# A change to a kernel

A Trainium2 kernel in raw Bass. Each change is traced through the code before it is run; then its result is given, and at the end why.

## The inputs

From the reference program:

~~~python
kernel_name = 'mk_metaformer_d2_conv_nchw256_r2_dd0124'
~~~

The reference program's inputs, by name, type and shape:

~~~text
x: float32 [4, 128, 32, 32]
L0_conv_offset_w: float32 [27, 128, 3, 3]
L0_conv_offset_b: float32 [27]
L0_conv_dcn_w: float32 [128, 128, 3, 3]
L0_ffn_attention_mask: float32 [8, 1, 1, 2048]
L0_ffn_wr: float32 [128, 1]
L0_ffn_br: float32 [1]
L0_ffn_w1: float32 [128, 512]
L0_ffn_b1: float32 [512]
L0_ffn_w2: float32 [512, 128]
L0_ffn_b2: float32 [128]
L1_conv_weight: float32 [128, 128, 3, 3]
L1_ffn_W_gat: float32 [128, 16]
L1_ffn_att_src: float32 [4, 4]
L1_ffn_att_dst: float32 [4, 4]
L1_ffn_b_gat: float32 [16]
L1_ffn_ln_gamma: float32 [16]
L1_ffn_ln_beta: float32 [16]
L1_ffn_W1: float32 [4, 128, 256]
L1_ffn_b1: float32 [4, 256]
L1_ffn_W2: float32 [4, 256, 128]
L1_ffn_b2: float32 [4, 128]
L1_ffn_edge_index: int32 [2, 524288]
~~~

## The kernel

This version passes the check below. Parts that the changes do not touch are left out, as marked.

~~~python
from collections import namedtuple
from contextlib import ExitStack
import numpy as np
import concourse.bass as bass
from concourse import mybir
F32 = mybir.dt.float32
BF16 = mybir.dt.bfloat16
I32 = mybir.dt.int32
ALU = mybir.AluOpType
ACT = mybir.ActivationFunctionType
AX_X = mybir.AxisListType.X
P = 128
IMGS = 4
SIDE = 32
POS = SIDE * SIDE
NODES = IMGS * POS
CHUNK = 512
CHUNKS = NODES // CHUNK
# ... lines 19 to 21 left out
SRC_T = POS // P
# ... lines 23 to 25 left out
LEAD = 3
# ... lines 27 to 35 left out
ECOLS = EDGES // P
FIRST = 32
KEPT1 = ECOLS // FIRST * 8
# ... lines 39 to 50 left out
KEY_PART = 1024
# ... lines 52 to 56 left out
EXPERTS = 4
HE = HEADS * EXPERTS
ROW = HE + HEADS
# ... lines 60 to 65 stand in the diff
        def sb(name, shape, dt=F32):
            return ctx.enter_context(nc.sbuf_tensor(name, shape, dt))
        def sem(name):
            return ctx.enter_context(nc.semaphore(name))
        banks = ctx.enter_context(nc.psum_tensor("banks", [P, 8, CHUNK], F32))
        ps = [banks[:, i, :] for i in range(8)]
        bank_of = lambda i, p=slice(0, P): banks[p, bass.ds(i, 1), :].rearrange("p o c -> p (o c)")
        X = sb("X", [P, CHUNKS, CHUNK])
        T = sb("T", [P, CHUNKS, CHUNK])
        wide_buf = sb("wide_buf", [P, SRC_T * TAPS * P + 4 * GROUP * CHUNK])
        scratch = wide_buf[:, 0:SRC_T * TAPS * P]
        RW = scratch[:, 0:NODES].rearrange("p (i c) -> p i c", c=CHUNK)
        YF = scratch[:, NODES:2 * NODES].rearrange("p (i c) -> p i c", c=CHUNK)
        XP = sb("XP", [P, IMGS, PAD, PAD])
        sq = sb("sq", [P, 2, CHUNK])
# ... lines 81 to 93 left out
        w_dcn = taps_w[:, 0:TAPS * P]
        shared = sb("shared", [P, 4096])
        split = lambda t: t.bitcast(BF16).rearrange("p (i c) -> p i c", c=CHUNK)
        HATS = [split(shared[:, 0:2048]), split(shared[:, 2048:4096])]
        sel = sb("sel", [P, 3 * TAPS, P], BF16)
        zero_b = sb("zero_b", [P, CHUNK], BF16)
        ident_b = sb("ident_b", [P, P], BF16)
# ... lines 101 to 104 left out
        YT = scratch[:, :].rearrange("p (t k) -> p t k", t=SRC_T)
        ten_flat = wide_buf[:, SRC_T * TAPS * P:]
        TEN = ten_flat.rearrange("p (a b c) -> p a b c", a=4, b=GROUP)
# ... lines 108 to 111 left out
        own_img = own_rows[:, LEAD * SIDE:LEAD * SIDE + POS]
        hat_x = small[:, 0:1024].rearrange("p (h c) -> p h c", h=2)
        near_w = [ten_flat[:, b * 2 * CHUNK:(b + 1) * 2 * CHUNK].rearrange("p (v c) -> p v c", v=2) for b in range(RING)]
# ... lines 115 to 133 left out
        code_i = TEN[:, 2:4, :, :].rearrange("p a b c -> p (a b c)").bitcast(I32)
# ... lines 135 to 140 left out
        def hat_space(t):
            hats, rest = (t[:, o:o + SRC_T * TAPS * WIN].rearrange("p (a r) -> p a r", r=WIN) for o in (0, 576))
            xs, x_rest = (t[:, o:o + SRC_T * TAPS].rearrange("p (t k) -> p t k", k=TAPS) for o in (1152, 1224))
            cols = [t[:, o:o + 1024].bitcast(BF16).rearrange("p (t k) -> p t k", k=2 * P) for o in (1296, 2320)]
            return hats, rest, xs, x_rest, cols
# ... lines 146 to 156 left out
        rest_n = sb("rest_n", [P, BATCH * P // ECOLS])
        counts_max = sb("counts_max", [P, 2])
        num = sb("num", [P, 11], I32)
# ... lines 160 to 173 stand in the diff
        table_d = nc.dram_tensor("table_d", (NODES, ROW), F32, kind="Internal").ap()
        w_gat = sb("w_gat", [P, HE])
        att = sb("att", [P, 2, HE])
# ... lines 177 to 196 left out
        spread_v = [[t[:, 0:GROUP * HIS * ROW].rearrange("p (k f) -> p k f", k=GROUP) for t in ts]
                    for ts in ((generic, T[:, :, :].rearrange("p i c -> p (i c)")), (small, pads))]
        m_w1 = pads[:, 2048:3072].rearrange("p (e h) -> p e h", e=EXPERTS)
        m_b1 = sb("m_b1", [P, EXPERTS, 2])
        m_w2 = pads[:, 3072:4096].rearrange("p (e k d) -> p e k d", e=EXPERTS, k=2)
# ... lines 202 to 207 left out
        mid = pads[:, 0:4 * CHUNK].rearrange("p (a b c) -> p a b c", a=2, b=2)
        y_exp = [scratch[:, 0:NODES], scratch[:, NODES:2 * NODES],
                 TEN[:, 0:2, :, :].rearrange("p a b c -> p (a b c)"), TEN[:, 2:4, :, :].rearrange("p a b c -> p (a b c)")]
        y_exp = [y.rearrange("p (i c) -> p i c", c=CHUNK) for y in y_exp]
        def image(t):
            return t[:, :, :].rearrange("p (n h) c -> p n (h c)", n=IMGS)
        x_in, wa_in, wb_in = sem("x_in"), sem("wa_in"), sem("wb_in")
        made = sem("made")
        padded = sem("padded")
        def layer_norm(tag, e):
            return LayerNorm(e, *(sem(f"{tag}_{n}") for n in LayerNorm._fields[1:]))
        ln0, ln1, ln2, ln3 = (layer_norm(f"ln{i}", e) for i, e in enumerate((0, 1, 0, 1)))
        off_ready, off_out, off_turned, offs_ready, prep_chain = (sem(f"off_{n}") for n in ("ready", "out", "turned", "offs", "chain"))
        hats_ready, rows_turned, rows_done, sel_made, far_sel, reps_made = (sem(n) for n in (
            "hats_ready", "rows_turned", "rows_done", "sel_made", "far_sel", "reps_made"))
        x_bc, y_bc, w_done, own_zero = (sem(n) for n in ("x_bc", "y_bc", "w_done", "own_zero"))
        bc_ready, ax_done, rx_done, txm_done = sem("bc_ready"), sem("ax_done"), sem("rx_done"), sem("txm_done")
        abs_done, relu_done, ten_done, main_done = sem("abs_done"), sem("relu_done"), sem("ten_done"), sem("main_done")
        own_ready = sem("own_ready")
        yt_ready, yt_done, res1 = sem("yt_ready"), sem("yt_done"), sem("res1")
        wrb_done = sem("wrb_done")
        rw_ready, rw_done, diag_done, col_done = sem("rw_ready"), sem("rw_done"), sem("diag_done"), sem("col_done")
        cmp_part, cmp_done, rank_ready, kept_done = sem("cmp_part"), sem("cmp_done"), sem("rank_ready"), sem("kept_done")
        h_ready, gelu_done, y_ready, yf_done = sem("h_ready"), sem("gelu_done"), sem("y_ready"), sem("yf_done")
        fin_a, fin_b, res2 = sem("fin_a"), sem("fin_b"), sem("res2")
        cv_ready, res3 = sem("cv_ready"), sem("res3")
        stored = sem("stored")
        passed = sem("passed")
        edges_first, edges_in, wc_in, wd_in = sem("edges_first"), sem("edges_in"), sem("wc_in"), sem("wd_in")
        k_front, k_tests, k_gens, e_step, e_chain, counted, reduced, made2 = sem("k_front"), sem("k_tests"), sem("k_gens"), sem("e_step"), sem("e_chain"), sem("counted"), sem("reduced"), sem("made2")
        left_known, left_coded, left_added, piece_made, piece_added = (sem(n) for n in (
            "left_known", "left_coded", "left_added", "piece_made", "piece_added"))
        batches_known, batch_ready, turned, turned_out, batch_known = (sem(n) for n in (
# ... lines 241 to 247 stand in the diff
        key1_in, idx1_ready, rows1_in, max1_done, m1_chain = (sem(n) for n in (
            "key1_in", "idx1_ready", "rows1_in", "max1_done", "m1_chain"))
        key2_in, idx2_ready, rows2_in, got2, exp2, spread2, summed2, m2_chain = (sem(n) for n in (
            "key2_in", "idx2_ready", "rows2_in", "got2", "exp2", "spread2", "summed2", "m2_chain"))
        rows1_b, rows2_b, used2, vals_ready, spread2_b, kept_chain, m3_chain, pair_chain, summed2_b = (sem(n) for n in (
            "rows1_b", "rows2_b", "used2", "vals_ready", "spread2_b", "kept_chain", "m3_chain", "pair_chain", "summed2_b"))
        f_exp, f_ask = sem("f_exp"), sem("f_ask")
        mid_ready, mid_done, my_ready, my_done = sem("mid_ready"), sem("mid_done"), sem("my_ready"), sem("my_done")
        gates_known, gates_ready, gated, gated_b, res4 = (sem(n) for n in ("gates_known", "gates_ready", "gated", "gated_b", "res4"))
        def spread(engine, half, g):
            ks = slice(GROUP * g, GROUP * (g + 1))
            return engine.tensor_tensor(spread_v[g][half].rearrange("p k (t f) -> p k t f", f=ROW),
                                        oh[half][:, ks, :].unsqueeze(3).to_broadcast([P, GROUP, HIS, ROW]),
                                        vals2[:, half, ks, :].unsqueeze(2).to_broadcast([P, GROUP, HIS, ROW]), ALU.mult)
# ... lines 262 to 272 left out
        tap_blocks = (slice(0, BLOCK_A), slice(BLOCK_A, TAPS))
        block_of = lambda k: 0 if k < BLOCK_A else 1
        def x_at(cols, p):
            return cols[:, :, X_AT:X_AT + 3 * TAPS].rearrange("p t (k s) -> p t k s", s=3)[:, :, :, p]
        def y_at(cols, taps, p):
            first = 0 if taps.start == 0 else P
            k = taps.stop - taps.start
            return cols[:, :, first:first + 3 * WIN * k].rearrange("p t (k s r) -> p t k s r", k=k, s=3)[:, :, :, p, :]
# ... lines 281 to 283 left out
        def _(sp):
            for n in range(IMGS):
                sp.dma_start(image(X)[:, n, :], a["x"][n].rearrange("c h w -> c (h w)")).then_inc(x_in, 16)
            for landed, cols in ((edges_first, slice(0, KEY_PART)), (edges_in, slice(KEY_PART, ECOLS))):
                sp.dma_start(src_i[:, cols], a["edges"][0].rearrange("(p c) -> p c", p=P)[:, cols]).then_inc(landed, 16)
                sp.dma_start(dst_i[:, cols], a["edges"][1].rearrange("(p c) -> p c", p=P)[:, cols]).then_inc(landed, 16)
            sp.dma_start(w_dcn[:, :], a["w_dcn"]).then_inc(wb_in, 16)
# ... lines 291 to 354 left out
        def _(pool):
# ... lines 356 to 372 left out
            nc.gpsimd.memset(zero_b[:, :], 0.0).then_inc(made, 1)
# ... lines 374 to 376 left out
            nc.gpsimd.tensor_copy(ident_b[:, :], ident[:, :]).then_inc(made, 1)
# ... lines 378 to 385 left out
            nc.gpsimd.tensor_copy(lane_b[:, :], lane[:, :]).then_inc(made2, 1)
# ... lines 387 to 406 left out
            x_rows = sel[:, 2 * TAPS:, :]
            for s in range(3):
                nc.gpsimd.affine_select(out=x_rows, in_=x_rows, compare_op=ALU.not_equal, fill=1.0, base=-X_AT - s,
# ... lines 410 to 416 stand in the diff
            pool.wait_ge(counted, 1)
            nc.gpsimd.partition_all_reduce(counts_max[:, :], counts[:, :], P, bass.bass_isa.ReduceOp.max).then_inc(reduced, 1)
            pool.wait_ge(counted, 2)
# ... lines 420 to 423 left out
            with pool.If(is_far > 0):
# ... lines 425 to 430 left out
                for n in range(IMGS):
                    pool.wait_ge(yt_done, 3 * SRC_T * n + 2)
                    nc.gpsimd.tensor_copy(own_img, image(T)[:, n, :]).then_inc(own_ready, 1)
            with pool.If(is_far < 1):
                nc.gpsimd.memset(own_rows, 0.0).then_inc(own_zero, 1)
                pool.wait_ge(own_zero, 1)
                nc.gpsimd.tensor_copy(own_img, image(T)[:, 0, :]).then_inc(own_ready, 1)
                with pool.Fori(0, IMGS - 1) as n:
                    pool.wait_ge(yt_ready, FILLS * (n + 1))
                    pool.sem_inc(passed, 1)
                    nc.gpsimd.tensor_copy(own_img, image(T)[:, bass.ds(n + 1, 1), :].rearrange("p o c -> p (o c)")).then_inc(own_ready, 1)
# ... lines 442 to 448 stand in the diff
                nc.gpsimd.tensor_tensor(X[:, i, :], X[:, i, :], T[:, i, :], ALU.add).then_inc(fin_b, 1)
            for n in range(IMGS):
                for h in range(2):
# ... lines 452 to 501 left out
        def _(act):
# ... lines 503 to 511 left out
            def key_tests(q):
                cols = bass.ts(q, KEY_PART)
                act.wait_ge(e_step, KEY_STEPS * q + 7)
                act.sem_inc(passed, 1)
                nc.scalar.activation(k_src, src_i[:, cols], ACT.Relu, scale=-float(NODES)).then_inc(k_front, 1)
                act.wait_ge(e_step, KEY_STEPS * q + 8)
                act.sem_inc(passed, 1)
                nc.scalar.activation(k_last, dst_i[:, cols], ACT.Identity, bias=k_bias[:, 0:1], scale=-1.0).then_inc(k_front, 1)
                act.wait_ge(e_step, KEY_STEPS * q + KEY_STEPS)
                act.sem_inc(passed, 1)
                nc.scalar.activation(k_node, dst_i[:, cols], ACT.Abs, bias=k_bias[:, 1:2]).then_inc(k_tests, 1)
# ... lines 523 to 535 left out
            def keep_offsets(n):
# ... lines 537 to 543 left out
                nc.scalar.copy(offs[:, SRC_T * n:SRC_T * (n + 1), 0:2 * TAPS], turned_at[:, :, 0:2 * TAPS]).then_inc(offs_ready, 1)
                nc.scalar.activation(masks[:, SRC_T * n:SRC_T * (n + 1), :], turned_at[:, :, 2 * TAPS:3 * TAPS], ACT.Sigmoid).then_inc(offs_ready, 1)
            def keep_rows(n, m):
                for h in range(2):
                    for b in range(2):
                        act.wait_ge(rows_turned, 4 * m + 2 * h + b + 1)
                        nc.scalar.copy(HATS[b][:, 2 * n + h, :], ps[4 + 2 * h + b][:, :]).then_inc(rows_done, 1)
            for n in range(IMGS):
                keep_offsets(n)
            for n in range(IMGS):
                keep_rows(n, n)
            act.wait_ge(batches_known, 1)
            is_far = act.value_load(num[0:1, N_FAR:N_FAR + 1], min_val=0, max_val=1)
# ... lines 557 to 581 left out
            with act.If(is_far < 1):
# ... lines 583 to 590 left out
                def keep_fills(s, at, free=None):
                    for f, (k, h) in unit_fills(s):
# ... lines 593 to 601 left out
                        nc.scalar.copy(out, tiles.rearrange("p (t c) -> p t c", c=P)).then_inc(yt_done, 1)
# ... lines 603 to 629 left out
            with act.Fori(0, batches) as b:
                act.wait_ge(batch_ready, b + 1)
                for q in range(BATCH // 4):
                    act.wait_ge(turned, b * (BATCH // 4) + q + 2)
                    nc.scalar.activation(routed[:, q * CHUNK:(q + 1) * CHUNK], ps[4 + q % 2][:, :], ACT.Relu,
# ... lines 635 to 670 left out
        def _(dve):
# ... lines 672 to 692 left out
            def chained(s_, first=0, apart=False):
                n = [0]
                def run(ins):
                    n[0] += 1
                    ins.then_inc(s_, 1)
                    dve.wait_ge(s_, first + n[0])
                    if apart:
                        dve.sem_inc(passed, 1)
                return run, n
            def make_keys(q):
                cols = bass.ts(q, KEY_PART)
# ... lines 704 to 706 left out
                run(nc.vector.tensor_scalar(k_lo, dst_i[:, cols], 0.0, float(LAST), ALU.max, ALU.min))
# ... lines 708 to 716 left out
                run(nc.vector.scalar_tensor_tensor(keys[:, cols], k_node, NONE, k_key, ALU.max, ALU.min))
# ... lines 718 to 729 left out
            run, _ = chained(e_chain)
# ... lines 731 to 739 left out
            for cols in near_space[4]:
                run(nc.vector.memset(cols, 0.0))
            def hats(n):
                hat, rest, xs, x_rest, cols = near_space
                cols = cols[n % 2]
# ... lines 745 to 751 left out
                run(nc.vector.tensor_tensor(by_tap(hat), own[:, :, 0:2 * TAPS:2].unsqueeze(3).to_broadcast(full),
                                            y_win[:, :].unsqueeze(1).unsqueeze(1).to_broadcast(full), ALU.subtract))
                nc.vector.tensor_tensor(xs, own[:, :, 1:2 * TAPS:2], x_own[:, :].unsqueeze(1).to_broadcast([P, SRC_T, TAPS]), ALU.add)
                run(nc.vector.scalar_tensor_tensor(hat, hat, -1.0, hat, ALU.mult, ALU.max))
                nc.vector.tensor_scalar(hat, hat, -1.0, 1.0, ALU.mult, ALU.add)
                run(nc.vector.tensor_copy(x_at(cols, 0), xs))
                nc.vector.scalar_tensor_tensor(hat, hat, 0.0, mask.unsqueeze(2).to_broadcast([P, SRC_T * TAPS, WIN]), ALU.max, ALU.mult)
                run(nc.vector.tensor_tensor(x_rest, xs, x_at(cols, 0), ALU.subtract))
                nc.vector.tensor_copy(x_at(cols, 1), x_rest)
                for taps in tap_blocks:
                    last = nc.vector.tensor_copy(y_at(cols, taps, 0), by_tap(hat)[:, :, taps, :])
                run(last)
                nc.vector.tensor_tensor(x_at(cols, 2), x_rest, x_at(cols, 1), ALU.subtract)
                for taps in tap_blocks:
                    last = nc.vector.tensor_tensor(by_tap(rest)[:, :, taps, :], by_tap(hat)[:, :, taps, :], y_at(cols, taps, 0), ALU.subtract)
                run(last)
                for taps in tap_blocks:
                    last = nc.vector.tensor_copy(y_at(cols, taps, 1), by_tap(rest)[:, :, taps, :])
                run(last)
                for taps in tap_blocks:
                    last = nc.vector.tensor_tensor(y_at(cols, taps, 2), by_tap(rest)[:, :, taps, :], y_at(cols, taps, 1), ALU.subtract)
# ... lines 773 to 791 left out
            lefts = dve.value_load(num[0:1, N_LEFT:N_LEFT + 1], min_val=1, max_val=(ECOLS - KEPT1) // 8)
            dve.sem_inc(left_known, 1)
            with dve.Fori(0, lefts) as r:
                step, _ = chained(r_chain, r * 3, True)
                step(nc.vector.max(top8[:, :], keys))
                step(nc.vector.tensor_copy(listed[:, bass.ds(KEPT1 + 8 * r, 8)], top8[:, :]))
# ... lines 798 to 822 stand in the diff
                              (keys[:, FRONT_N:KEPT1].rearrange("p (c k) -> p c k", k=8 - FRONT), by_part[:, :, FRONT:8]),
                              (keys[:, KEPT1:ECOLS], listed[:, KEPT1:ECOLS])):
                run(nc.vector.tensor_scalar(out_, in_, 1.0, 0.0, ALU.add, ALU.max))
# ... lines 826 to 843 left out
            with dve.Fori(0, in_a) as r:
                step, _ = chained(rb_chain, r * 3, True)
# ... lines 846 to 849 left out
            with dve.If(in_b > 0):
                with dve.Fori(0, in_b) as r:
                    step, _ = chained(rb_chain, (in_a + r) * 3, True)
# ... lines 853 to 858 left out
            def weights(n, k, h):
# ... lines 860 to 864 left out
                for g in range(2):
                    b, v = 2 * h + g, 2 * u + g
                    dve.wait_ge(relu_done, v + 1)
                    nc.vector.tensor_tensor(TEN[:, b, :, :], TEN[:, b, :, :],
                                            txm[:, h:h + 1, :].to_broadcast([P, GROUP, CHUNK]), ALU.mult).then_inc(ten_done, 1)
            def one_hot(n, k, h):
# ... lines 871 to 888 stand in the diff
                y_rest = rest.rearrange("p a r -> p (a r)")[:, 0:SRC_T * TAPS].rearrange("p (t k) -> p t k", k=TAPS)
                ys, m_rest = (value.rearrange("p a r -> p (a r)")[:, o:o + SRC_T * TAPS].rearrange("p (t k) -> p t k", k=TAPS) for o in (0, 72))
                for cols in far_cols:
                    run(nc.vector.memset(cols, 0.0))
                for n in range(IMGS):
                    cols = far_cols[n % 2]
# ... lines 895 to 899 left out
                    run(nc.vector.tensor_tensor(xs, own[:, :, 1:2 * TAPS:2], x_own[:, :].unsqueeze(1).to_broadcast([P, SRC_T, TAPS]), ALU.add))
                    for source, left, places in ((ys, y_rest, lambda p: [(taps, y_at(cols, taps, p)[:, :, :, 0]) for taps in tap_blocks]),
                                                 (mask, m_rest, lambda p: [(taps, y_at(cols, taps, p)[:, :, :, 1]) for taps in tap_blocks]),
                                                 (xs, x_rest, lambda p: [(slice(0, TAPS), x_at(cols, p))])):
# ... lines 904 to 912 left out
                dve.wait_ge(rows_done, 8 * IMGS)
                dve.sem_inc(txm_done, 2)
                dve.sem_inc(ten_done, 4)
                dve.sem_inc(yt_done, 2)
                with dve.Fori(0, IMGS) as n:
                    dve.wait_ge(main_done, 4 + 4 * TAPS * n)
                    for q in range(3 * SRC_T):
# ... lines 920 to 926 stand in the diff
                            one_hot(n, k, h)
                    for k in range(PIECES // 2, TAPS):
                        for h in range(2):
# ... lines 930 to 933 left out
            with dve.If(is_far < 1):
                dve.sem_inc(w_done, 2)
                def near_unit(n, s):
# ... lines 937 to 940 left out
                    nc.vector.tensor_tensor(near_w[s % RING], banks[:, 0:2, :],
                                            hat_x[:, h:h + 1, :].to_broadcast([P, 2, CHUNK]), ALU.mult).then_inc(w_done, 1)
                    if s < PIECES:
# ... lines 944 to 950 left out
                    image_sums(n)
                with dve.Fori(0, IMGS) as n:
                    for s in range(2 * TAPS):
# ... lines 954 to 959 stand in the diff
            dve.wait_ge(wb_in, WB_)
            dve.sem_inc(rw_done, 2)
            with dve.Fori(0, IMGS) as n:
# ... lines 963 to 967 left out
            nc.vector.tensor_tensor(YF[:, :, :].rearrange("p a (b c) -> p (a b) c", c=P),
                                    RW[:, :, :].rearrange("p a (b c) -> p (a b) c", c=P),
                                    ident[:, :].unsqueeze(1).to_broadcast([P, TILES, P]), ALU.mult).then_inc(diag_done, 1)
# ... lines 971 to 976 left out
            with dve.Fori(0, IMGS) as n:
                dve.wait_ge(rank_ready, n + 1)
                rows = image(RW)
                for t in range(SRC_T):
                    own = w_col[:, n, t:t + 1]
                    e = (t + 1) * P
                    nc.vector.tensor_scalar(tie[:, :], rows[:, n, e - P:e], own, None, ALU.is_equal).then_inc(cmp_part, 1)
# ... lines 984 to 1008 left out
            with dve.Fori(0, batches) as b:
                run, n = chained(b_chain, b * BATCH_STEPS, True)
                dve.sem_inc(batch_ready, 1)
                for c in range(BATCH // 16):
                    dve.wait_ge(turned_out, b * (BATCH // 4) + 4 * (c + 1) + 2)
                    dve.sem_inc(passed, 1)
                    part = routed[:, c * 4 * CHUNK:(c + 1) * 4 * CHUNK]
# ... lines 1016 to 1059 left out
                def emit(at, part, place=None):
                    step, _ = chained(r2_chain, at * 5, True)
# ... lines 1062 to 1067 left out
                    if place is None:
                        dve.sem_inc(r2_chain, 1)
# ... lines 1070 to 1080 left out
            run, _ = chained(t_chain)
# ... lines 1082 to 1091 left out
            run, _ = chained(t_chain, 2)
# ... lines 1093 to 1161 left out
            step, _ = chained(m1_chain)
# ... lines 1163 to 1283 left out
            run(nc.vector.tensor_tensor(square(1), other, mine, ALU.is_equal))
            run(nc.vector.tensor_tensor(pair[:, 1, :, :], pair[:, 1, :, :],
                                        below[:, :, :].rearrange("p i j -> p (i j)").unsqueeze(1).to_broadcast([P, HIS, EXPERTS * EXPERTS]), ALU.mult))
# ... lines 1287 to 1313 left out
        def _(pe):
            def mm(o, l, r, start, stop, **kw):
                return nc.tensor.matmul(o, l, r, start=start, stop=stop, **kw)
            def norm(ln, res, credit):
                pe.sem_inc(ln.var_ready, 2)
                for i in range(CHUNKS + 2):
                    if i < CHUNKS:
# ... lines 1321 to 1323 left out
                        mm(ps[i % 2][:, :], mean_w[:, :], X[:, i, :], True, True).then_inc(ln.mean_ready, 1)
                    if i >= 2:
                        pe.wait_ge(ln.squared, i - 1)
                        for j in range(CHUNK // P):
                            t = (i - 2) * (CHUNK // P) + j
                            last = mm(ps[2][:, t:t + 1], sq[:, i % 2, j * P:(j + 1) * P], mean_w[:, 0:1], True, True)
                        last.then_inc(ln.var_ready, 1)
                pe.wait_ge(ln.inv_ready, 1)
                for i in range(CHUNKS):
                    pe.wait_ge(ln.normed, i + 1)
                    for j in range(CHUNK // P):
                        t = i * (CHUNK // P) + j
                        last = mm(ps[6 + i % 2][:, j * P:(j + 1) * P], inv[:, t:t + 1].to_broadcast([P, P]), ident[:, :], True, True)
# ... lines 1337 to 1343 left out
            def conv(w, m, done):
                with pe.Fori(0, IMGS) as n:
                    for h in range(2):
                        for k in range(TAPS):
                            dy, dx = divmod(k, 3)
                            last = mm(bank_of(2 * n + h, slice(0, m)), w[:, k, :],
                                      XP[:, n, HROWS * h + dy:HROWS * h + dy + HROWS, dx:dx + SIDE], k == 0, k == TAPS - 1)
                        last.then_inc(done, 1)
            for n in range(IMGS):
                for h in range(2):
                    if n > 0:
                        pe.wait_ge(off_out, 2 * n + h - 1)
                    for k in range(TAPS):
                        dy, dx = divmod(k, 3)
                        last = mm(ps[h][0:32, :], w_off[:, k, :],
# ... lines 1359 to 1368 left out
            def turn_rows(m, cols):
                pe.wait_ge(hats_ready, m + 1 if m < IMGS else m + 2)
                for h in range(2):
                    for b in range(2):
                        if m > 0:
                            pe.wait_ge(rows_done, 4 * (m - 1) + 2 * h + b + 1)
                        for j in range(4):
                            last = mm(ps[4 + 2 * h + b][:, j * P:(j + 1) * P], cols[:, 4 * h + j, b * P:(b + 1) * P], ident_b[:, :], True, True)
                        last.then_inc(rows_turned, 1)
            for n in range(IMGS):
                turn_rows(n, near_space[4][n % 2])
            def broadcast(n, k, h):
                u = (n * TAPS + k) * 2 + h
                pe.wait_ge(abs_done, 2 * u + 2)
                mm(ps[h][:, :], sel[:, k, :], HATS[block_of(k)][:, 2 * n + h, :], True, True)
                pe.wait_ge(ax_done, u + 1)
                mm(ps[2][:, :], sel[:, 2 * TAPS + k, :], HATS[0][:, 2 * n + h, :], True, True)
                pe.wait_ge(txm_done, u + 2)
                mm(ps[3][:, :], sel[:, TAPS + k, :], HATS[block_of(k)][:, 2 * n + h, :], True, True).then_inc(bc_ready, 1)
            def sample(n, k, h):
                u = (n * TAPS + k) * 2 + h
                for g in range(2):
                    v = 2 * u + g
                    pe.wait_ge(ten_done, v + 5)
                    for j in range(GROUP):
                        last = mm(ps[4 + h][:, :], YT[:, GROUP * g + j, k * P:(k + 1) * P], TEN[:, 2 * h + g, j, :], False, False,
                                  skip_group_check=True)
                    last.then_inc(main_done, 1)
# ... lines 1397 to 1418 stand in the diff
                for n in range(IMGS):
                    turn_rows(IMGS + n, far_space[4][n % 2])
                pe.wait_ge(rows_done, 8 * IMGS)
                pe.wait_ge(far_sel, 13)
                pe.sem_inc(main_done, 4)
                with pe.Fori(0, IMGS) as n:
                    broadcast(n, 0, 0)
                    pe.wait_ge(res1, 2 * n + 2)
# ... lines 1427 to 1438 stand in the diff
                        broadcast(n, k, 1)
                        sample(n, k, 0)
                        if 2 * k < PIECES:
# ... lines 1442 to 1445 left out
                        if 2 * k < PIECES:
                            add_piece(n, k, 1)
                pe.nop()
            def near_broadcast(n, s):
                u, (k, h) = n * (2 * TAPS) + s, divmod(s, 2)
                pe.wait_ge(ax_done, u + 1)
                mm(ps[2][:, :], sel[:, 2 * TAPS + k, :], HATS[0][:, 2 * n + h, :], True, True).then_inc(x_bc, 1)
                pe.wait_ge(w_done, u + 2)
                for v in range(2):
                    last = mm(ps[1 - v][:, :], sel[:, 2 * k + v, :], HATS[block_of(k)][:, 2 * n + h, :], True, True)
# ... lines 1456 to 1459 left out
            def make_fills(s, at):
                for f, (k, h) in unit_fills(s):
                    e = (f - 3) % FILLS
                    if not isinstance(at, int) or at + e >= 2:
                        pe.wait_ge(yt_done, at + e - (1 if f else 0))
                    bank = ps[(3, 6)[f % 2]]
                    if h == 2:
                        last = mm(bank[:, 0:3 * P], own_tile(k, SRC_T), w_dcn[:, k * P:(k + 3) * P], True, True)
                    else:
                        for j in range(4):
                            last = mm(bank[:, j * P:(j + 1) * P], own_tile(k, 4 * h + j), w_dcn[:, k * P:(k + 1) * P], True, True)
                    last.then_inc(yt_ready, 1)
            def near_sample(n, s):
                u, (k, h) = n * (2 * TAPS) + s, divmod(s, 2)
                pe.wait_ge(yt_done, FILLS * n + 2 * k + k // 3 + (1 if k % 3 else 0) + 2 + (1 if h and k % 3 == 0 else 0))
                pe.wait_ge(w_done, u + 3)
                w = near_w[s % RING].rearrange("p v (j c) -> p (v j) c", c=P)
                for j in range(5):
# ... lines 1478 to 1481 left out
                    last = mm(ps[4 + h][:, max(j - 1, 0) * P:min(j + 1, 4) * P], tile,
                              w[:, a:z + 1:max(z - a, 1), :], False, False, skip_group_check=True)
                last.then_inc(main_done, 1)
            with pe.If(is_far < 1):
# ... lines 1486 to 1489 left out
                with pe.Fori(0, IMGS) as n:
                    near_broadcast(n, 0)
                    for s in range(2 * TAPS):
                        if s + 1 < 2 * TAPS:
                            near_broadcast(n, s + 1)
                        if s == 0:
# ... lines 1496 to 1503 stand in the diff
                        if 0 < s <= PIECES:
                            add_piece(n, *divmod(s - 1, 2))
# ... lines 1506 to 1509 left out
            with pe.Fori(0, IMGS) as n:
                for h in range(2):
# ... lines 1512 to 1514 left out
                    mm(ps[h][:, :], wr_b[:, :], T[:, i, :], True, True).then_inc(rw_ready, 1)
            with pe.Fori(0, IMGS) as n:
                for h in range(2):
                    i = 2 * n + h
                    for c in range(HID):
                        pe.wait_ge(gelu_done, HID * i + c + 1)
                        mm(ps[4 + c % 2][:, :], f_w1[:, c * P:(c + 1) * P], T[:, i, :], True, True).then_inc(h_ready, 1)
                    pe.wait_ge(gelu_done, HID * (i + 1) + 2)
                    pe.wait_ge(yf_done, i + 1)
                    for c in range(HID):
                        last = mm(ps[6 + h][:, :], f_w2[:, c, :], hid[h][:, c, :], c == 0, c == HID - 1)
# ... lines 1526 to 1528 left out
                for h in range(2):
                    for t in range(SRC_T):
                        last = mm(ps[2 + h][:, :], ones_b[:, :], cmp_b[:, t, h * CHUNK:(h + 1) * CHUNK],
# ... lines 1532 to 1553 left out
            for t in range(TILES):
                i, j = divmod(t, CHUNK // P)
                last = mm(ps[0][:, t * HE:(t + 1) * HE], T[:, i, j * P:(j + 1) * P], w_gat[:, :], True, True)
            last.then_inc(feat_ready, 1)
            def hidden(i, e):
                v = EXPERTS * i + e
                for c in range(2):
                    pe.wait_ge(mid_done, 2 * v + c + 1)
                    mm(ps[2 + c][:, :], m_w1[:, e, c * P:(c + 1) * P], T[:, i, :], True, True).then_inc(mid_ready, 1)
            def expert_out(i, e):
# ... lines 1564 to 1566 left out
                for c in range(2):
                    last = mm(ps[4 + e % 2][:, :], m_w2[:, e, c, :], mid[:, e % 2, c, :], c == 0, c == 1)
# ... lines 1569 to 1579 left out
            for b in range(2):
                mm(ps[b][:, 0:wide_hi], zero_b[:, 0:P], zero_b[:, 0:wide_hi], True, False, skip_group_check=True)
# ... lines 1582 to 1584 left out
            with pe.Fori(0, total) as r:
                for g in range(2):
                    for half in range(2):
                        pe.wait_ge((spread2, spread2_b)[g], 2 * r + half + 1 + 2 * g)
                        for k in range((GROUP, GROUP // 2)[g]):
                            for b in range(2):
                                last = mm(ps[b][:, 0:wide_hi], ident[:, :], spread_v[g][half][:, k, b * wide_hi:(b + 1) * wide_hi],
                                          False, False, skip_group_check=True)
# ... lines 1593 to 1641 left out
~~~

## The check

Each version is built for the chip and then run in the instruction-level simulator with its race detector on. The run must end, and the outputs must be finite and agree with the reference within bounds. A version can fail by a data race, a semaphore race, a deadlock, NaN or inf, wrong values, a read of memory that it has not written, or a refusal by the build. The simulator fills memory that was never written with NaN and refuses most reads of bytes that still belong to an earlier tile.

## Change 1, to the kernel above

~~~diff
--- before.py
+++ after.py
@@ -60,6 +60,7 @@
 HIS = TILES
 PIECE = 16
 PIECES = KEPT1 // PIECE // IMGS
+DIGIT = 64
 LayerNorm = namedtuple("LayerNorm", "eps mean_ready centred squared var_ready std_ready inv_ready spread normed")
 def metaformer_kernel(nc, a, out):
     with ExitStack() as ctx:
@@ -160,14 +161,13 @@
         N_LEFT, N_A, N_B, N_BATCH, N_EA, N_EB, N_BASE, N_ALL, N_FAR, N_KEPT, N_REST = range(11)
         lane = sb("lane", [P, P])
         lane_b = sb("lane_b", [P, P], BF16)
-        lo_b = sb("lo_b", [P, KEPT1], BF16)
-        hi_b = sb("hi_b", [P, KEPT1], BF16)
+        digits = sb("digits", [P, 2, KEPT1], BF16)
         left_i = sb("left_i", [P, 2, 8], I32)
         left_b = sb("left_b", [P, 2, 8], BF16)
         pads = XP[:, :, :, :].rearrange("p n r c -> p (n r c)")
-        oh_lo = pads[:, 0:2048].bitcast(BF16).rearrange("p (h l c) -> p h l c", h=2, l=P)
-        oh_hi = pads[:, 2048:2560].bitcast(BF16).rearrange("p (h l c) -> p h l c", h=2, l=HIS)
-        lane_rep = pads[:, 2560:3584].bitcast(BF16).rearrange("p (l c) -> p l c", c=PIECE)
+        oh_d = pads[:, 0:2048].bitcast(BF16).rearrange("p (h d l c) -> p h d l c", h=2, d=2, l=DIGIT)
+        lane_rep = pads[:, 2048:2560].bitcast(BF16).rearrange("p (l c) -> p l c", c=PIECE)
+        last_sum = pads[0:DIGIT, 2560:2560 + DIGIT]
         to_last = sb("to_last", [P, HIS])
         rounds_d = nc.dram_tensor("rounds_d", (MAX_ROUNDS, P, ROUND), F32, kind="Internal").ap()
         generic_d = nc.dram_tensor("generic_d", (P, MAX_BATCHES * BATCH), F32, kind="Internal").ap()
@@ -241,7 +241,7 @@
             "batches_known", "batch_ready", "turned", "turned_out", "batch_known"))
         batch_in, generic_made, generic_out = sem("batch_in"), sem("generic_made"), sem("generic_out")
         round_ready, round_stored, rounds_known = sem("round_ready"), sem("round_stored"), sem("rounds_known")
-        r2_chain, shares_added = sem("r2_chain"), sem("shares_added")
+        r2_chain, summed_last = sem("r2_chain"), sem("summed_last")
         r_chain, rb_chain, b_chain = sem("r_chain"), sem("rb_chain"), sem("b_chain")
         feat_ready, t_chain, table_ready, table_out, last_in = (sem(n) for n in (
             "feat_ready", "t_chain", "table_ready", "table_out", "last_in"))
@@ -410,7 +410,7 @@
                                         pattern=[[-3, TAPS], [0, P]], channel_multiplier=1).then_inc(sel_made, 1)
                 pool.wait_ge(sel_made, 8 + s)
             pool.wait_ge(off_ready, CHUNKS)
-            nc.gpsimd.tensor_copy(lane_rep, lane_b[:, :].unsqueeze(2).to_broadcast([P, P, PIECE])).then_inc(reps_made, 1)
+            nc.gpsimd.tensor_copy(lane_rep, lane_b[:, 0:DIGIT].unsqueeze(2).to_broadcast([P, DIGIT, PIECE])).then_inc(reps_made, 1)
             pool.wait_ge(hats_ready, IMGS + 1)
             pool.wait_ge(rows_turned, 4 * IMGS)
             nc.gpsimd.memset(generic[:, :], 0.0).then_inc(made2, 1)
@@ -442,7 +442,7 @@
                 pool.wait_ge(own_ready, IMGS)
                 pool.sem_inc(own_ready, 1)
                 pool.nop()
-            pool.wait_ge(piece_added, PIECES * IMGS + 2)
+            pool.wait_ge(summed_last, 1)
             nc.gpsimd.memset(XP[:, :, :, :], 0.0).then_inc(made2, 1)
             for i in range(CHUNKS):
                 pool.wait_ge(ln1.normed, i + 3)
@@ -798,25 +798,23 @@
                 step(nc.vector.match_replace(keys, top8[:, :], keys, NONE))
             code = code_i[:, 0:KEPT1]
             run(nc.vector.tensor_scalar(code, listed[:, 0:KEPT1], -1.0, -1.0, ALU.mult, ALU.add))
-            run(nc.vector.tensor_scalar(code_i[:, KEPT1:2 * KEPT1], code, P - 1, None, ALU.bitwise_and))
-            run(nc.vector.tensor_copy(lo_b[:, :], code_i[:, KEPT1:2 * KEPT1]))
-            run(nc.vector.tensor_scalar(code, code, 7, None, ALU.arith_shift_right))
-            run(nc.vector.tensor_copy(hi_b[:, :], code))
+            run(nc.vector.tensor_scalar(code_i[:, KEPT1:2 * KEPT1], code, DIGIT - 1, None, ALU.bitwise_and))
+            run(nc.vector.tensor_copy(digits[:, 0, :], code_i[:, KEPT1:2 * KEPT1]))
+            run(nc.vector.tensor_scalar(code, code, 6, None, ALU.arith_shift_right))
+            run(nc.vector.tensor_copy(digits[:, 1, :], code))
             with dve.Fori(0, lefts) as r:
                 step, _ = chained(left_coded, r * 7)
                 step(nc.vector.tensor_scalar(left_i[:, 0, :], listed[:, bass.ds(KEPT1 + 8 * r, 8)], -1.0, -1.0, ALU.mult, ALU.add))
-                step(nc.vector.tensor_scalar(left_i[:, 1, :], left_i[:, 0, :], P - 1, None, ALU.bitwise_and))
-                step(nc.vector.tensor_scalar(left_i[:, 0, :], left_i[:, 0, :], 7, None, ALU.arith_shift_right))
-                step(nc.vector.tensor_copy(left_b[:, 0, :], left_i[:, 0, :]))
-                step(nc.vector.tensor_copy(left_b[:, 1, :], left_i[:, 1, :]))
+                step(nc.vector.tensor_scalar(left_i[:, 1, :], left_i[:, 0, :], DIGIT - 1, None, ALU.bitwise_and))
+                step(nc.vector.tensor_scalar(left_i[:, 0, :], left_i[:, 0, :], 6, None, ALU.arith_shift_right))
+                step(nc.vector.tensor_copy(left_b[:, 1, :], left_i[:, 0, :]))
+                step(nc.vector.tensor_copy(left_b[:, 0, :], left_i[:, 1, :]))
                 dve.wait_ge(left_added, r + 1)
                 dve.wait_ge(reps_made, 1)
-                step(nc.vector.tensor_tensor(oh_lo[:, 0, :, 0:8], left_b[:, 1, :].unsqueeze(1).to_broadcast([P, P, 8]),
-                                             lane_rep[:, :, 0:8], ALU.is_equal))
-                step(nc.vector.tensor_tensor(oh_hi[:, 0, :, 0:8], left_b[:, 0, :].unsqueeze(1).to_broadcast([P, HIS, 8]),
-                                             lane_rep[:, 0:HIS, 0:8], ALU.is_equal))
+                for d in range(2):
+                    step(nc.vector.tensor_tensor(oh_d[:, 0, d, :, 0:8], left_b[:, d, :].unsqueeze(1).to_broadcast([P, DIGIT, 8]),
+                                                 lane_rep[:, :, 0:8], ALU.is_equal))
             dve.wait_ge(left_added, lefts + 1)
-            run(nc.vector.tensor_copy(to_last[:, :], ps[7][:, 0:HIS]))
             dve.wait_ge(made2, 7)
             by_part = listed[:, 0:KEPT1].rearrange("p (c k) -> p c k", k=8)
             for out_, in_ in ((keys[:, 0:FRONT_N].rearrange("p (c k) -> p c k", k=FRONT), by_part[:, :, 0:FRONT]),
@@ -871,18 +869,13 @@
                 u = PIECES * n + 2 * k + h
                 dve.wait_ge(piece_added, u + 1)
                 cols = bass.ds(u * PIECE, PIECE)
-                nc.vector.tensor_tensor(oh_lo[:, h, :, :], lo_b[:, cols].unsqueeze(1).to_broadcast([P, P, PIECE]),
-                                        lane_rep, ALU.is_equal)
-                nc.vector.tensor_tensor(oh_hi[:, h, :, :], hi_b[:, cols].unsqueeze(1).to_broadcast([P, HIS, PIECE]),
-                                        lane_rep[:, 0:HIS, :], ALU.is_equal).then_inc(piece_made, 1)
+                nc.vector.tensor_tensor(oh_d[:, h, :, :, :], digits[:, :, cols].unsqueeze(2).to_broadcast([P, 2, DIGIT, PIECE]),
+                                        lane_rep.unsqueeze(1).to_broadcast([P, 2, DIGIT, PIECE]), ALU.is_equal).then_inc(piece_made, 1)
             def image_sums(n):
-                dve.wait_ge(piece_added, PIECES * (n + 1) + 2)
-                nc.vector.tensor_tensor(to_last[:, :], to_last[:, :], ps[7][:, 0:HIS], ALU.add).then_inc(shares_added, 1)
                 for h in range(2):
                     i = 2 * n + h
                     nc.vector.tensor_tensor(X[:, i, :], X[:, i, :], ps[4 + h][:, :], ALU.add).then_inc(res1, 1)
             is_far = dve.value_load(num[0:1, N_FAR:N_FAR + 1], min_val=0, max_val=1)
-            dve.sem_inc(shares_added, 1)
             dve.sem_inc(res1, 2)
             with dve.If(is_far > 0):
                 value, rest, xs, x_rest, far_cols = far_space
@@ -920,7 +913,7 @@
                         t, g = divmod(q, 3)
                         w = min(CHUNK, TAPS * P - g * CHUNK)
                         dve.wait_ge(yt_ready, 3 * SRC_T * n + q + 1)
-                        nc.vector.tensor_copy(YT[:, t, g * CHUNK:g * CHUNK + w], ps[6 + q % 2][:, 0:w]).then_inc(yt_done, 1)
+                        nc.vector.tensor_copy(YT[:, t, g * CHUNK:g * CHUNK + w], ps[6][:, 0:w]).then_inc(yt_done, 1)
                     with dve.Fori(0, PIECES // 2) as k:
                         for h in range(2):
                             weights(n, k, h)
@@ -954,6 +947,13 @@
                         near_unit(n, s)
                 last_sums(IMGS - 1)
                 dve.nop()
+            dve.wait_ge(piece_added, PIECES * IMGS + 2)
+            run(nc.vector.tensor_copy(last_sum, ps[7][DIGIT:P, 0:DIGIT]))
+            run(nc.vector.tensor_tensor(last_sum, last_sum, ps[7][0:DIGIT, 0:DIGIT], ALU.add))
+            for d in range(2):
+                last = nc.vector.tensor_copy(to_last[d * DIGIT:(d + 1) * DIGIT, :], last_sum[:, d:DIGIT:2])
+            run(last)
+            dve.sem_inc(summed_last, 1)
             dve.wait_ge(wb_in, WB_)
             nc.vector.tensor_copy(wr_b[:, :], wr[:, 0:1].to_broadcast([P, P])).then_inc(wrb_done, 1)
             norm(ln1, res1, 2)
@@ -1397,22 +1397,24 @@
             pe.wait_ge(wb_in, WB_)
             pe.wait_ge(rows_done, 4 * IMGS)
             pe.wait_ge(sel_made, 10)
+            def add_column(h, c):
+                side = slice(c % 2 * DIGIT, (c % 2 + 1) * DIGIT)
+                return mm(ps[7][side, 0:DIGIT], oh_d[:, h, 0, :, c], oh_d[:, h, 1, :, c], False, False, skip_group_check=True)
             pe.wait_ge(left_known, 1)
             lefts = pe.value_load(num[0:1, N_LEFT:N_LEFT + 1], min_val=1, max_val=(ECOLS - KEPT1) // 8)
-            mm(ps[7][:, 0:HIS], zero_b[:, 0:P], zero_b[:, 0:HIS], True, False, skip_group_check=True)
+            mm(ps[7][:, 0:DIGIT], zero_b[:, 0:P], zero_b[:, 0:DIGIT], True, False, skip_group_check=True)
             pe.sem_inc(left_added, 1)
             with pe.Fori(0, lefts) as r:
                 pe.wait_ge(left_coded, r * 7 + 7)
                 for c in range(8):
-                    last = mm(ps[7][:, 0:HIS], oh_lo[:, 0, :, c], oh_hi[:, 0, :, c], False, False, skip_group_check=True)
+                    last = add_column(0, c)
                 last.then_inc(left_added, 1)
             pe.wait_ge(batches_known, 1)
             pe.sem_inc(piece_added, 2)
             def add_piece(n, k, h):
                 pe.wait_ge(piece_made, PIECES * n + 2 * k + h + 1)
                 for c in range(PIECE):
-                    last = mm(ps[7][:, 0:HIS], oh_lo[:, h, :, c], oh_hi[:, h, :, c], k + h + c == 0,
-                              2 * k + h == PIECES - 1 and c == PIECE - 1)
+                    last = add_column(h, c)
                 last.then_inc(piece_added, 1)
             is_far = pe.value_load(num[0:1, N_FAR:N_FAR + 1], min_val=0, max_val=1)
             with pe.If(is_far > 0):
@@ -1427,12 +1429,11 @@
                     for h in range(2):
                         mm(ps[4 + h][:, :], zero_b[:, 0:P], zero_b[:, :], True, False, skip_group_check=True)
                     pe.wait_ge(own_ready, n + 1)
-                    pe.wait_ge(shares_added, n + 1)
                     for q in range(3 * SRC_T):
                         t, g = divmod(q, 3)
                         w = min(CHUNK, TAPS * P - g * CHUNK)
-                        pe.wait_ge(yt_done, 3 * SRC_T * n + q + 1)
-                        mm(ps[6 + q % 2][:, 0:w], own_img[:, t * P:(t + 1) * P], w_dcn[:, g * CHUNK:g * CHUNK + w],
+                        pe.wait_ge(yt_done, 3 * SRC_T * n + q + 2)
+                        mm(ps[6][:, 0:w], own_img[:, t * P:(t + 1) * P], w_dcn[:, g * CHUNK:g * CHUNK + w],
                            True, True).then_inc(yt_ready, 1)
                     pe.wait_ge(yt_done, 3 * SRC_T * (n + 1) + 2)
                     for k in range(TAPS):
@@ -1496,8 +1497,6 @@
                             pe.wait_ge(res1, 2 * n + 2)
                             for b in range(2):
                                 mm(ps[4 + b][:, :], zero_b[:, 0:P], zero_b[:, :], True, False, skip_group_check=True)
-                        if s == 1:
-                            pe.wait_ge(shares_added, n + 1)
                         if s == 2 * TAPS - 2:
                             pe.wait_ge(own_ready, n + 2)
                         make_fills(s, FILLS * n + 3)
~~~

### Trace

1. Hunks in order.
 - Constants: `DIGIT = 64`.
 - Buffers: `lo_b`/`hi_b` become `digits` [P,2,KEPT1]. `oh_lo`/`oh_hi` become `oh_d` in pads 0:2048. `lane_rep` is pads 2048:2560. `last_sum` is partitions 0-63, pads 2560:2624.
 - Semaphores: `shares_added` becomes `summed_last`.
 - Pool: `lane_rep` is filled with 64 lanes, and the XP memset waits on `summed_last`.
 - Vector: codes are split at 6 bits, one-hots go into `oh_d`, and the early `to_last` copy from bank 7 is gone. `image_sums` loses its wait and its add. The far copy reads only `ps[6]`. A new final block uses `run`.
 - Tensor: `add_column` alternates partition halves of bank 7 over 64 columns, and pieces no longer restart the group. Far fills use `ps[6]`, and the `shares_added` waits are gone.

2. Do the new views fit? `oh_d` holds 2·2·64·16 = 4096 bf16 = 2048 words. `lane_rep` holds 64·16 = 1024 bf16 = 512 words. `last_sum` takes 64 words after that. The three are disjoint, and all lie inside XP. `digits` is the same size as `lo_b` plus `hi_b`.

3. Is the digit mapping right? HIS = 4096/128 = 32. A node is hi·64 + lo, and also t·128 + p, so p = (hi%2)·64 + lo and t = hi//2. The line `to_last[d * DIGIT:(d + 1) * DIGIT, :], last_sum[:, d:DIGIT:2]` moves columns d, d+2, …, 32 of them, which is exactly that map. In the left loop the high digit goes to `left_b[:, 1, :]` and the low digit to `left_b[:, 0, :]`, matching `digits`. The left steps number 5 + 2 = 7, equal to `r * 7 + 7`.

4. Do the one-hot buffers get overwritten early? Piece u waits for `piece_added >= u + 1`. The Tensor engine adds 2 at the start, so pieces 0..u-2 are finished. For u=0, left reads of half 0 are covered by `left_added, lefts + 1`. For u=2 the wait is 3, so piece 0, the last reader of half 0, is done. The last piece follows the same rule.

5. Are the bank 7 bits right? `mm(ps[7][:, 0:DIGIT], zero_b[:, 0:P], ..., True, False` covers all four quadrants and columns 0:64. The Trainium skill's PSUM page says such a write clears the bank's bits and then sets those of its columns, so later matmuls without the first flag add. The halves start at partitions 0 and 64, whole quadrants and legal column tiles.

6. Who else writes bank 7 between that zero and the final read? On the near path, broadcasts use banks 0-2, fills use 3 and 6, and samples use 4 and 5, so it stays free. On the far path, directly after `pe.If(is_far > 0)`, `turn_rows(IMGS + n, ...)` writes `ps[4 + 2 * h + b]`; with h=b=1 that is `ps[7]`, all 512 columns, with start True. The left sums used to be copied out first by `to_last[:, :], ps[7][:, 0:HIS]`. That copy is removed, and nothing zeroes bank 7 again before `add_column`. The far path therefore adds pieces onto transposed rows: wrong counts. This needs `is_far` = 1.

7. Far fills: the Tensor engine waits for `3 * SRC_T * n + q + 2`, and the Vector engine seeds `yt_done` with 2. For n=0, q=0 the wait is 2 and is met at once. For q=1 it is 3, meaning copy 0 is done. The single bank 6 is safe, also at q=23, which waits 25.

8. `image_sums` read `ps[4 + h]` after a wait on `piece_added`, now removed. Piece PIECES-1 did not guarantee the final samples anyway, so that order has to come from a wait in the callers, whose lines are partly left out. No finding here.

9. The new block: `dve.wait_ge(piece_added, PIECES * IMGS + 2)` counts 2 plus all pieces, which is reachable. The add takes one PSUM input and one SBUF input, both starting at partition 0. `run(last)` follows two copies on the in-order Vector queue. `summed_last` rises only after `run`'s wait, so the Pool memset of XP cannot overtake the reads of `last_sum`.

10. What does `run` wait for? `chained` keeps a Python counter: `n[0] += 1`, `ins.then_inc(s_, 1)`, `dve.wait_ge(s_, first + n[0])`. The counter advances when the code is traced, whether or not the branch executes at run time. The printed rebinding before the block is `run, _ = chained(e_chain)`.

11. Does a run-time branch use the same `run`? Inside `dve.If(is_far > 0)` stand `run(nc.vector.memset(cols, 0.0))` for each of the two `far_cols`, then per image at least `run(nc.vector.tensor_tensor(xs, ...))`. That is at least 2 + 4 = 6 traced increments that execute only when `is_far` is 1.

12. Take `is_far` = 0. Let the chain stand at C before the branches. After tracing the far block the counter is at least C+6, while the semaphore holds C. The new `run(nc.vector.tensor_copy(last_sum, ps[7][DIGIT:P, 0:DIGIT]))` raises the semaphore to C+1 and waits for at least C+7. The Vector engine then stops. `summed_last` never rises, Pool never clears XP, and the next norm never starts.

13. Does anything make up the difference? The printed start of the near branch adds only `dve.sem_inc(w_done, 2)`, and its printed end is `last_sums(IMGS - 1)` and `dve.nop()`. Some lines in both branches are left out, so a rebinding of `run` or a top-up there cannot be excluded. The older code shows no use of this `run` after the branches before `run, _ = chained(t_chain)`, so it had no visible need for a top-up.

14. With `is_far` = 1 the counter matches and the block proceeds, but step 6 spoils the counts.

15. Weighing: the near path should stop at the first new `run`, and the far path should give wrong counts. The inputs' branch is not stated; the near path is the one with the tuned window, so it is the likelier. The forecast is a hang on the Vector engine, with wrong values as the alternative if the far path is taken. A pass would need a left-out line that rebinds or tops up the chain.

Verdict before the run: it deadlocks (chance of passing: 13 in 100).

### Result

The version deadlocked.

~~~text
DeadlockException: Deadlock detected!
simulate(): machine quiescent with 24 timeline(s) still parked — deadlock:
  core 0 I-1355: parked on SemWait { wait: SyncWait { sync_type: semaphore, id: 114, ant_name: Some("ln1_centred"), wait_mode: sem_ge_imm, wait_value: Some(3), wait_reg: None }, receive_overhead_ns: 4 }
  core 0 I-3398: parked on SemWait { wait: SyncWait { sync_type: semaphore, id: 192, ant_name: Some("e_chain"), wait_mode: sem_ge_imm, wait_value: Some(174), wait_reg: None }, receive_overhead_ns: 7 }
  core 0 I-481: parked on SemWait { wait: SyncWait { sync_type: semaphore, id: 213, ant_name: Some("summed_last"), wait_mode: sem_ge_imm, wait_value: Some(1), wait_reg: None }, receive_overhead_ns: 35 }
[cut]
~~~

## Trying a fix

Steps 10 to 12 found it: I-3398 waits for `e_chain` 174, a total including the skipped far increments. I-481 lacks `summed_last`, and I-1355 lacks `ln1_centred`. The block needs a count rising on both paths; `summed_last` can serve. Step 6's bank 7 overwrite needs another bank.

~~~diff
--- before.py
+++ after.py
@@ -72,4 +72,5 @@
         ps = [banks[:, i, :] for i in range(8)]
         bank_of = lambda i, p=slice(0, P): banks[p, bass.ds(i, 1), :].rearrange("p o c -> p (o c)")
+        row_bank = lambda m, h, b: ps[3 if m >= IMGS and h + b == 2 else 4 + 2 * h + b]
         X = sb("X", [P, CHUNKS, CHUNK])
         T = sb("T", [P, CHUNKS, CHUNK])
@@ -443,5 +444,5 @@
                 pool.sem_inc(own_ready, 1)
                 pool.nop()
-            pool.wait_ge(summed_last, 1)
+            pool.wait_ge(summed_last, 3)
             nc.gpsimd.memset(XP[:, :, :, :], 0.0).then_inc(made2, 1)
             for i in range(CHUNKS):
@@ -548,5 +549,5 @@
                     for b in range(2):
                         act.wait_ge(rows_turned, 4 * m + 2 * h + b + 1)
-                        nc.scalar.copy(HATS[b][:, 2 * n + h, :], ps[4 + 2 * h + b][:, :]).then_inc(rows_done, 1)
+                        nc.scalar.copy(HATS[b][:, 2 * n + h, :], row_bank(m, h, b)[:, :]).then_inc(rows_done, 1)
             for n in range(IMGS):
                 keep_offsets(n)
@@ -949,10 +950,10 @@
                 dve.nop()
             dve.wait_ge(piece_added, PIECES * IMGS + 2)
-            run(nc.vector.tensor_copy(last_sum, ps[7][DIGIT:P, 0:DIGIT]))
-            run(nc.vector.tensor_tensor(last_sum, last_sum, ps[7][0:DIGIT, 0:DIGIT], ALU.add))
+            fold, _ = chained(summed_last)
+            fold(nc.vector.tensor_copy(last_sum, ps[7][DIGIT:P, 0:DIGIT]))
+            fold(nc.vector.tensor_tensor(last_sum, last_sum, ps[7][0:DIGIT, 0:DIGIT], ALU.add))
             for d in range(2):
                 last = nc.vector.tensor_copy(to_last[d * DIGIT:(d + 1) * DIGIT, :], last_sum[:, d:DIGIT:2])
-            run(last)
-            dve.sem_inc(summed_last, 1)
+            fold(last)
             dve.wait_ge(wb_in, WB_)
             nc.vector.tensor_copy(wr_b[:, :], wr[:, 0:1].to_broadcast([P, P])).then_inc(wrb_done, 1)
@@ -1374,5 +1375,5 @@
                             pe.wait_ge(rows_done, 4 * (m - 1) + 2 * h + b + 1)
                         for j in range(4):
-                            last = mm(ps[4 + 2 * h + b][:, j * P:(j + 1) * P], cols[:, 4 * h + j, b * P:(b + 1) * P], ident_b[:, :], True, True)
+                            last = mm(row_bank(m, h, b)[:, j * P:(j + 1) * P], cols[:, 4 * h + j, b * P:(b + 1) * P], ident_b[:, :], True, True)
                         last.then_inc(rows_turned, 1)
             for n in range(IMGS):
~~~

`summed_last` starts at zero and rises to 3 on either path, so the fold cannot inherit skipped increments, and Pool clears XP only after the third. No semaphore is added. The far rows now pass through bank 3, which `broadcast` reuses only after `rows_done`. The left-out Scalar far lines likely call `keep_rows` with m from IMGS up. The main risk is a race in `image_sums`, whose wait the change removed, or wrong sums that the deadlock hid. Chance of passing: 80 in 100.

The patched version passed the check.

The pass confirms that the fold on `summed_last` ends the deadlock, and it cures that fault; the patched version was not run on a chip. The bank 3 hunks act only where `is_far` is 1. The failing run had skipped that branch, so they are not proven, and they rest on a guess that left-out Scalar lines call `keep_rows` with m from IMGS up. No overlap is given up on the near path. Rebinding `run` by `chained(summed_last)` would be the same cure; a count restarted at zero on `e_chain` would not serve, since that semaphore already stands above the first numbers and the waits would hold nothing back.

## Why change 1 failed

The deciding rule comes from the code: `chained` advances `n[0] += 1` when a line is traced, and `dve.wait_ge(s_, first + n[0])` fixes that number in the wait, whether or not a branch runs.

Before the change no printed `run` on this chain followed the branches, so the skipped counts did no harm. A chip would hang too: the Trainium skill's page on debugging hangs names unsatisfiable semaphore waits as a cause (not run).

The trace in hindsight. The forecast was right, and by the real cause. Steps 10 to 12 decided it. The failing run settles the doubt in step 13, which rested on left-out lines: nothing topped up or rebound the chain.

Step 6 is false in "adds pieces onto transposed rows". In `turn_rows` each of the four matmuls has start True, and each clears the whole bank's bits, so columns 0:64 end with bits clear. The first `add_column` in each half overwrites; what is lost is the left sums. The counts would still be wrong (far path, not run). The patched version moves that far transpose from bank 7 to bank 3.

Step 12's "the next norm never starts" is likely false: an instruction already waits on `ln1_centred`.

Step 8 leaned on left-out lines; step 15's choice of branch was a guess, which the deadlock bears out.

To carry over. When a change adds waits through a helper that counts increments at trace time, check whether the same counter also advanced inside a run-time branch that may be skipped. When an early copy out of a PSUM bank is removed, list the later writes to the copied columns, and the later matmuls with start True anywhere in that bank on the same quadrants.
